# A change to a kernel

A Trainium2 kernel in raw Bass for eight cores. Each change is traced through the code before it is run; then its result is given, and at the end why.

## The inputs

The reference program's inputs, by name, type and shape, before any split over the cores:

~~~text
x: float32 [4, 512, 512]
ctx_1024: float32 [4, 512, 256]
g_xattn: float32 [2]
g_ffn: float32 [2]
L0_xattn_Wq: float32 [128, 256]
L0_xattn_bq: float32 [128]
L0_xattn_Wk: float32 [128, 256]
L0_xattn_bk: float32 [128]
L0_ffn_w_gate_up: float32 [4096, 512]
L0_ffn_w_down: float32 [512, 2048]
L1_xattn_Wq: float32 [512, 2048]
L1_xattn_Wk: float32 [256, 2048]
L1_xattn_Wv: float32 [256, 2048]
L1_xattn_Wo: float32 [2048, 512]
L1_xattn_gq: float32 [128]
L1_xattn_gk: float32 [128]
L1_ffn_gate_w: float32 [512, 8]
L1_ffn_w1: float32 [8, 512, 256]
L1_ffn_b1: float32 [8, 256]
L1_ffn_w2: float32 [8, 256, 512]
L1_ffn_b2: float32 [8, 512]
L1_ffn_shared_w1: float32 [512, 512]
L1_ffn_shared_b1: float32 [512]
L1_ffn_shared_w2: float32 [512, 512]
L1_ffn_shared_b2: float32 [512]
~~~

## The kernel

This version passes the check below. Parts that the changes do not touch are left out, as marked.

~~~python
from contextlib import ExitStack
import numpy as np
from concourse import mybir
F32 = mybir.dt.float32
F32R = mybir.dt.float32r
ALU = mybir.AluOpType
ACT = mybir.ActivationFunctionType
AX_X = mybir.AxisListType.X
CORES = 8
P = 128
B, S, D = 4, 512, 512
N = B * S // CORES
HALVES = S // N
T = N // P
SC = S // P
DC = D // P
CC = 256 // P
# ... lines 18 to 21 left out
H, HD = 16, 128
PAIRS = H // 2
QUADS = H // 4
E = 8
EXPERT_GROUPS = E + 2
EPS = 1e-5
TILE = 1024
# ... lines 29 to 42 stand in the diff
for _g in range(SWIGLU_GROUPS + 1):
    for _block in ([("g", _g), ("u", _g)] if _g < SWIGLU_GROUPS else []) + ([("d", _g - 1)] if _g else []):
        SWIGLU_ORDER += [_block] + SWIGLU_FILL.get(_block, [])
EVAC_ORDER = []
for _x in SWIGLU_ORDER:
    EVAC_ORDER.append(_x)
    if _x[0] in "gud" or (_x[0] == "K" and _x[2] == 3):
        EVAC_ORDER.append(("split", _x[:2]))
for _n in range(len(EVAC_ORDER) - 1, -1, -1):
    if EVAC_ORDER[_n][0] == "split":
        _m = _n + 1
# ... lines 54 to 61 stand in the diff
KV_BANK = HEAD_BANKS + [2 + n % 2 for n in range(len(KV_TASKS) - len(HEAD_BANKS) - len(GAP_BANKS))] + GAP_BANKS
OUT_FIRST = {h: [(h - 1, t) for t in range(T)] for h in range(1, H)}
# ... lines 64 to 67 left out
QUERY_LEAD = 3
# ... lines 69 to 72 left out
ATTENTION_TILES = [("Wq", 1)] + [x for p in range(2, PAIRS) for x in (("Wq", p), ("Wo", p - 2))] + [
    ("Wo", PAIRS - 2), ("Wo", PAIRS - 1)]
EXPERT_TILES = [("w1", 0)] + [x for g in range(1, EXPERT_GROUPS) for x in (("w1", g), ("w2", g - 1))] + [
# ... lines 76 to 84 stand in the diff
    return OUT_ORDER.index((h, t)) + 1
def kv_at(task):
    return KV_TASKS.index(task)
def kv_done(n):
    return KV_BANK[:n + 1].count(KV_BANK[n])
def kv_count(kind, task):
    return [x[0] for x in KV_TASKS[:kv_at(task) + 1]].count(kind)
def three(nc, out, a_hi, a_lo, b_hi, b_lo, first, last):
    nc.tensor.matmul(out, a_hi, b_hi, start=first, stop=False)
    nc.tensor.matmul(out, a_hi, b_lo, start=False, stop=False)
    return nc.tensor.matmul(out, a_lo, b_hi, start=False, stop=last)
def expert_parts(g):
    return LAST_PARTS if g == EXPERT_GROUPS - 1 else [(t, slice(0, D)) for t in range(T)]
def f32(ap):
    return ap.bitcast(F32)
def build(nc, x_in, ctx_in, wa_in, wkv_in, wb_in, wc_in, wd_in, cols_in, gate_in, b2_in, out):
    ctx = ExitStack()
    with ctx:
        def sb(name, shape, dt=F32):
            return ctx.enter_context(nc.sbuf_tensor(name, shape, dt))
        def sem(name):
            return ctx.enter_context(nc.semaphore(name))
        X = sb("X", [P, T, D])
        XN = sb("XN", [P, T, D])
        P32 = XN
        RAW = sb("RAW", [P, RAW_SLOTS, TILE])
        SQ = sb("SQ", [P, 512])
        IDENT = sb("IDENT", [P, P])
        COLS = sb("COLS", [P, NCOL])
# ... lines 114 to 118 left out
        ONE = sb("ONE", [P, 2])
        WARM = sb("WARM", [P, 2])
        ST = sb("ST", [P, T, 6])
# ... lines 122 to 127 stand in the diff
        RSUM = sb("RSUM", [P, SC])
        NB = sb("NB", [P, T])
        SSK = sb("SSK", [P, SC, 4])
        RK = sb("RK", [P, SC, 4])
        VQ = sb("VQ", [P, 2 * T])
        SQ_Q = sb("SQ_Q", [P, 2 * HD])
        RQ = sb("RQ", [P, 2, 2, T])
        XTh = sb("XTh", [P, DC, N], F32R)
        XTl = sb("XTl", [P, DC, N], F32R)
        W_hi = sb("W_hi", [P, RING, TILE], F32R)
        W_lo = sb("W_lo", [P, RING, TILE], F32R)
        CP = sb("CTX_OR_PROBS", [P, 2, TILE], F32R)
        QH = sb("HIDDEN_OR_QUERIES", [P, 2, 512], F32R)
        KT = sb("KT", [P, H * 2 * S], F32R)
        V012 = sb("V012", [P, 3, 2, SC, 512], F32R)
        with nc.sbuf_tensor("WORK", [P, 4096], F32) as WORK:
            pass
        V3 = sb("V3", [P, 2, SC, 512], F32R)
        PS = ctx.enter_context(nc.psum_tensor("PS", [P, 8, 512], F32))
        CTh, CTl = (CP[:, k, :].rearrange("p (c n) -> p c n", c=CC) for k in range(2))
        PTh, PTl = (CP[:, k, :].rearrange("p (c n) -> p c n", c=SC) for k in range(2))
        K32 = WORK[:, 2048:4096].rearrange("p (t n) -> p t n", t=SC)
        def keys(h):
            return KT[:, 2 * S * h:2 * S * h + S], KT[:, 2 * S * h + S:2 * S * (h + 1)]
        def values(q):
# ... lines 153 to 159 stand in the diff
        ctx_hi, ctx_lo, wa_hi, wa_lo = (sem(n) for n in ("ctx_hi", "ctx_lo", "wa_hi", "wa_lo"))
# ... lines 161 to 176 stand in the diff
        lgt_mm, lgt, lg_mm, lg, gate_exp, gate_step, gates, gt_mm, gt_hi, gt_lo = (
            sem("d_" + n) for n in ("lgt_mm", "lgt", "lg_mm", "lg", "gate_exp", "gate_step", "gates", "gt_mm", "gt_hi", "gt_lo"))
# ... lines 179 to 200 left out
        def wait_tile(pe, tile):
            i = TILE_AT[tile]
            pe.wait_ge(w_lo[LO_ON_VECTOR[i]], lo_count(i))
# ... lines 204 to 209 left out
        def tile_lo(eng, ops, i):
            eng.wait_ge(w_hi, i + 1)
            ops.tensor_tensor(W_lo[:, i % RING, :], RAW[:, raw_of(i)[0], :], f32(W_hi[:, i % RING, :]),
                              ALU.subtract).then_inc(w_lo[LO_ON_VECTOR[i]], 1)
        def lo_after(eng, ops, tile):
            i = TILE_AT[tile] + RING
            if i < len(TILES) and LO_ON_VECTOR[i] == (ops is nc.vector):
                tile_lo(eng, ops, i)
        def tile_after(act, tile):
# ... lines 219 to 236 stand in the diff
                                    ALU.mult).then_inc(ln_xn, 1)
        def ln_transpose(pe, k, t):
            pe.wait_ge(ln_xn, T * k + t + 1)
            for c in range(DC):
                last = nc.tensor.transpose(PS[:, LN_BANKS[k][t], c * P:(c + 1) * P], XN[:, t, c * P:(c + 1) * P], IDENT[:, :])
            last.then_inc(ln_tr, 1)
# ... lines 243 to 245 left out
        def ln_hi_part(act, k, t):
            bank, hi, _ = ln_tile(k, t)
            act.wait_ge(ln_tr, T * k + t + 1)
            nc.scalar.activation(hi, bank, ACT.Copy).then_inc(ln_hi, 1)
        def ln_lo_part(dve, k, t):
            bank, hi, lo = ln_tile(k, t)
            dve.wait_ge(ln_hi, T * k + t + 1)
            nc.vector.tensor_tensor(lo, bank, f32(hi), ALU.subtract).then_inc(ln_lo, 1)
        def kv_tensor(pe, task):
            kind, q, t = task
            n = kv_at(task)
            bank = KV_BANK[n]
# ... lines 258 to 264 stand in the diff
                for c in range(SC):
# ... lines 266 to 277 stand in the diff
            n = kv_at(task)
# ... lines 279 to 303 stand in the diff
                nc.vector.scalar_tensor_tensor(kl, bank, GQK[:, 0:1], f32(kh), ALU.mult, ALU.subtract).then_inc(
                    kv_free[KV_BANK[n]], 1)
            else:
                vh, vl = values(q)
                dve.wait_ge(v_hi, kv_count("V", task))
# ... lines 309 to 316 stand in the diff
            pool.wait_ge(k_rms, n)
            k = K32[:, t, :].rearrange("p (h d) -> p h d", h=4)
            nc.gpsimd.tensor_tensor(k, k, RK[:, t, :].unsqueeze(2).to_broadcast([P, 4, HD]), ALU.mult).then_inc(k_norm, 1)
        AP32 = WORK[:, 0:2048].rearrange("p (t n) -> p t n", t=SC)
        APTh = KT[:, 8192:10240].rearrange("p (c m) -> p c m", c=SC)
        APTl = KT[:, 10240:12288].rearrange("p (c m) -> p c m", c=SC)
        QKh = KT[:, 12288:13312].rearrange("p (j n) -> p j n", j=2)
# ... lines 324 to 330 stand in the diff
            at = 2 * S * h
            return KT[:, at:at + N], KT[:, at + N:at + 2 * N]
# ... lines 333 to 340 left out
        BIAS = [COLS[:, COL_BQ:COL_BQ + 1], COLS[:, COL_BK:COL_BK + 1]]
        A_QK_BANK = [2, 3]
        GATE_BANK, UP_BANK = [6, 4], [7, 5]
        Q_BANK, O_BANK, S_BANK, T_BANK = 2, 3, 4, 6
        LG_BANK, GT_BANK, E1_BANK, E2_BANK = 0, 1, [2, 3], [4, 6]
        Q32 = SQ
        LOG = SQ[:, 0:16].rearrange("p (t e) -> p t e", t=T)
        RANK = SQ[:, 16:32].rearrange("p (t e) -> p t e", t=T)
        GATES = SQ[:, 32:50].rearrange("p (t e) -> p t e", t=T)
        GS = SQ[:, 50:66].rearrange("p (t e) -> p t e", t=T)
        LGT = XN[0:E, 1, 0:N]
        LMAX, GSUM = SQ[:, 66:68], SQ[:, 68:70]
        CMP, CEQ = (SQ[:, 192 + 128 * k:320 + 128 * k].rearrange("p (t e j) -> p t e j", t=T, e=E) for k in range(2))
# ... lines 354 to 367 stand in the diff
                    sp.dma_start(RAW[:, raw_of(i)[0], :], tile_source(tile)).then_inc(raw_ld[raw_of(i)[0]], 16)
                    if tile == ("Wq", 0):
                        sp.dma_start(GATE_RAW[:, :, :], gate_in).then_inc(gate_ld, 16)
# ... lines 371 to 376 left out
            def _(pool):
# ... lines 378 to 388 left out
                def tile_after(tile):
                    lo_after(pool, nc.gpsimd, tile)
                def query_rms(p):
                    pool.wait_ge(q_sq, T * (p + 1))
                    nc.gpsimd.tensor_scalar(VQ[:, :], VQ[:, :], HD * EPS, None, ALU.add).then_inc(vq, 1)
                    pool.wait_ge(vq, p + 1)
                    if p >= 2:
# ... lines 396 to 418 stand in the diff
                tile_after(("Wq", 0))
                tile_after(("V", 3))
                for h in range(H):
                    if h % 2 and h + 1 < H:
# ... lines 423 to 444 stand in the diff
                    nc.scalar.activation(AP32[:, t, :], PS[:, 4 + t, :], ACT.Exp, bias=NMAX[:, t:t + 1],
                                         accum_out=SUMS[:, t:t + 1]).then_inc(a_exp, 1)
                def attention_hi(c):
                    act.wait_ge(a_t_mm, c + 1)
# ... lines 449 to 486 stand in the diff
                        tile_after(act, g)
                    elif kind == "g":
# ... lines 489 to 495 left out
                    elif kind == "d":
                        if g + 1 < SWIGLU_GROUPS:
# ... lines 498 to 519 stand in the diff
                    act.wait_ge(pv_mm, h + 1)
                    nc.scalar.activation(head_parts(h)[0], PS[:, O_BANK, 0:N], ACT.Copy).then_inc(o_hi, 1)
# ... lines 522 to 524 left out
                    ln_hi_part(act, 2, t)
                kv_scalar(act, GAP_FILL[3])
# ... lines 527 to 532 stand in the diff
                nc.scalar.activation(WARM[:, 0:1], ONE[:, 0:1], ACT.Exp).then_inc(warm, 1)
                kv_scalar(act, GAP_FILL[6])
                tile_after(act, ("Wq", 0))
                exps(0, 0)
# ... lines 537 to 542 stand in the diff
                        head_hi(h - 1)
                    for j in range(2):
# ... lines 545 to 547 left out
                        nc.scalar.activation(CP[:, 0, 512 * j:512 * (j + 1)], PS[:, T_BANK + j, :], ACT.Copy).then_inc(c_t_hi, 1)
                    for tile in FIRST_RELEASES.get(h, []):
# ... lines 550 to 563 stand in the diff
                        split_queries(h // 2 + 1)
                    if h == 8:
# ... lines 566 to 602 left out
                        tile_after(act, ("w2", g - 1))
            @block.vector
            def _(dve):
# ... lines 606 to 610 left out
                for c in range(CC):
                    dve.wait_ge(ctx_hi, c + 1)
                    nc.vector.tensor_tensor(CTl[:, c, :], RAW[:, 0, c * S:(c + 1) * S], f32(CTh[:, c, :]),
                                            ALU.subtract).then_inc(ctx_lo, 1)
# ... lines 615 to 625 stand in the diff
                def attention_norm(t):
                    dve.wait_ge(a_exp, t + 1)
# ... lines 628 to 656 stand in the diff
                                                   ALU.add).then_inc(acc, 1)
                dve.wait_ge(tanh_done, 1)
# ... lines 659 to 682 stand in the diff
                    if block_ in late_keys:
                        continue
                    if kind == "split":
                        lo_after(dve, nc.vector, g)
# ... lines 687 to 695 stand in the diff
                        if g + 1 < SWIGLU_GROUPS:
                            hidden_lo(g + 1)
# ... lines 698 to 709 left out
                    ln_lo_part(dve, 2, t)
                for task in GAP_FILL[2:4]:
# ... lines 712 to 727 stand in the diff
                def maximum(h, t):
# ... lines 729 to 731 left out
                    dve.wait_ge(c_max, n)
                    if t == 0:
# ... lines 734 to 740 stand in the diff
                        n = T * h + t + 1
# ... lines 742 to 748 stand in the diff
                    nc.vector.tensor_tensor(CP[:, 1, half], PS[:, T_BANK + j, :], f32(CP[:, 0, half]),
                                            ALU.subtract).then_inc(c_t_lo, 1)
# ... lines 751 to 851 left out
            def _(pe):
# ... lines 853 to 857 left out
                for c in range(CC):
                    for sem_, value, w, rows in ((ctx_hi, c + 1, WAh, CTh), (wa_lo, 1, WAl, CTh), (ctx_lo, c + 1, WAh, CTl)):
# ... lines 860 to 862 left out
                        for j in range(2):
                            last = nc.tensor.matmul(PS[:, A_QK_BANK[j], :], w[:, c, j * P:(j + 1) * P], rows[:, c, :],
# ... lines 865 to 875 stand in the diff
                    kv_tensor(pe, ("V", 0, t))
# ... lines 877 to 882 left out
                kv_tensor(pe, ("V", 1, 0))
                kv_tensor(pe, ("V", 1, 1))
# ... lines 885 to 907 stand in the diff
                    kind, g = block_[:2]
# ... lines 909 to 913 left out
                    if kind == "d":
                        pe.wait_ge(h_lo, g + 1)
                        for t in range(T):
                            rows = slice(t * P, (t + 1) * P)
                            for i in range(IC):
                                last = three(nc, PS[:, t, :], Hh[:, i, rows], Hl[:, i, rows], wh[:, i * D:(i + 1) * D],
                                             wl[:, i * D:(i + 1) * D], g == 0 and i == 0, g == SWIGLU_GROUPS - 1 and i == IC - 1)
# ... lines 921 to 927 stand in the diff
                            w = slice(c * GCOLS + i * P, c * GCOLS + (i + 1) * P)
                            last = three(nc, PS[:, bank, i * N:(i + 1) * N], wh[:, w], wl[:, w], XTh[:, c, :], XTl[:, c, :],
# ... lines 930 to 936 left out
                    wait_tile(pe, ("Wq", p))
# ... lines 938 to 951 left out
                def scores(h):
                    kh, kl = keys(h)
# ... lines 954 to 960 stand in the diff
                    for j in range(2):
# ... lines 962 to 1034 left out
                    wait_tile(pe, ("w2", g))
# ... lines 1036 to 1095 left out
    w1, w2, b1 = ([shared[0], *experts, shared[1]] for experts, shared in (
        (a["L1_ffn_w1"], [a["L1_ffn_shared_w1"][:, s] for s in halves]),
        (a["L1_ffn_w2"], [a["L1_ffn_shared_w2"][s] for s in halves]),
        (a["L1_ffn_b1"], [a["L1_ffn_shared_b1"][s] for s in halves])))
# ... lines 1100 to 1119 left out
~~~

## The check

Each version is built for the chip and then run in the instruction-level simulator with its race detector on. The run must end, and the outputs must be finite and agree with the reference within bounds. A version can fail by a data race, a semaphore race, a deadlock, NaN or inf, wrong values, a read of memory that it has not written, or a refusal by the build. The simulator fills memory that was never written with NaN and refuses most reads of bytes that still belong to an earlier tile.

## Change 1, to the kernel above

~~~diff
--- before.py
+++ after.py
@@ -29,14 +29,15 @@
 COL_BQ, COL_BK, COL_GQ, COL_GK, COL_B1 = 4, 5, 6, 7, 8
 NCOL = COL_B1 + EXPERT_GROUPS * IC
 RAW_SLOTS, RING = 3, 4
-WARM_UP, KEEP_WARM = 7, (6, 5)
+WARM_UP, KEEP_WARM = 12, (6, 5)
 SWIGLU_FILL = {
+    ("g", 0): [("K", 0, 2)], ("u", 0): [("K", 0, 3)],
     ("u", 1): [("KT", 0, 0), ("KT", 0, 1)], ("d", 0): [("KT", 0, 2), ("KT", 0, 3)],
     ("g", 2): [("K", 1, 0), ("K", 1, 1)], ("u", 2): [("K", 1, 2), ("K", 1, 3)],
-    ("d", 2): [("KT", 1, 0), ("KT", 1, 1)], ("g", 4): [("KT", 1, 2), ("KT", 1, 3), ("K", 2, 0)],
-    ("u", 4): [("K", 2, 1), ("K", 2, 2)], ("d", 3): [("K", 2, 3)],
-    ("d", 4): [("KT", 2, 0), ("KT", 2, 1)], ("g", 6): [("KT", 2, 2), ("KT", 2, 3), ("K", 3, 0)],
-    ("u", 6): [("K", 3, 1), ("K", 3, 2)], ("d", 5): [("K", 3, 3)],
+    ("u", 3): [("KT", 1, 0), ("KT", 1, 1)], ("d", 2): [("KT", 1, 2), ("KT", 1, 3)],
+    ("g", 4): [("K", 2, 0), ("K", 2, 1)], ("u", 4): [("K", 2, 2), ("K", 2, 3)],
+    ("u", 5): [("KT", 2, 0), ("KT", 2, 1)], ("d", 4): [("KT", 2, 2), ("KT", 2, 3)],
+    ("g", 6): [("K", 3, 0), ("K", 3, 1)], ("u", 6): [("K", 3, 2), ("K", 3, 3)],
     ("d", 6): [("KT", 3, j) for j in range(4)],
 }
 SWIGLU_ORDER = []
@@ -54,8 +55,12 @@
         while _m < len(EVAC_ORDER) and EVAC_ORDER[_m][0] == "KT":
             _m += 1
         EVAC_ORDER.insert(_m - 1, EVAC_ORDER.pop(_n))
-HEAD_FILL = [("V", 0, t) for t in range(4)] + [("V", 1, t) for t in range(4)] + [("K", 0, t) for t in range(4)]
-HEAD_BANKS = [0, 1, 2, 3, 0, 1, 4, 5, 0, 1, 0, 1]
+for _block in (("g", 0), ("u", 0)):
+    EVAC_ORDER.remove(("split", _block))
+    EVAC_ORDER.insert(max(EVAC_ORDER.index(("split", _x)) for _x in (("K", 0), ("g", 0)) if ("split", _x) in EVAC_ORDER) + 1,
+                      ("split", _block))
+HEAD_FILL = [("V", 0, t) for t in range(4)] + [("V", 1, t) for t in range(4)] + [("K", 0, 0), ("K", 0, 1)]
+HEAD_BANKS = [0, 1, 2, 3, 0, 1, 2, 3, 0, 1]
 GAP_FILL = [("V", 2, t) for t in range(4)] + [("V", 3, t) for t in range(4)]
 KV_TASKS = [x for x in HEAD_FILL + SWIGLU_ORDER + GAP_FILL if x[0] in ("K", "KT", "V")]
 GAP_BANKS = [2, 3, 6, 7] + [2, 3, 6, 7, 3, 6, 7, 3]
@@ -76,9 +81,9 @@
     ("w2", EXPERT_GROUPS - 1)]
 LAST_PARTS = [(t, slice(0, D)) for t in range(T - 1)] + [(T - 1, slice(n * D // 2, (n + 1) * D // 2)) for n in range(2)]
 SWIGLU_TILES = [(x[0], x[1]) for x in SWIGLU_ORDER if x[0] in "gud" or (x[0] in ("K", "V") and x[2] == 3)]
-TILES = [("V", 0), ("V", 1), ("K", 0)] + SWIGLU_TILES + [("V", 2), ("Wq", 0), ("V", 3)] + ATTENTION_TILES + EXPERT_TILES
+TILES = [("V", 0), ("V", 1), ("K", 0)] + [x for x in SWIGLU_TILES if x != ("K", 0)] + [("V", 2), ("Wq", 0), ("V", 3)] + ATTENTION_TILES + EXPERT_TILES
 TILE_AT = {tile: i for i, tile in enumerate(TILES)}
-LO_ON_VECTOR = [tile[0] in ("g", "d", "w2") or tile in (("V", 0), ("K", 1), ("K", 2), ("V", 2)) for tile in TILES]
+LO_ON_VECTOR = [tile[0] in ("g", "d", "w2") and tile != ("g", 0) or tile in (("K", 1), ("K", 2), ("V", 2)) for tile in TILES]
 def lo_count(i):
     return LO_ON_VECTOR[:i + 1].count(LO_ON_VECTOR[i])
 def wo_count(h, t):
@@ -122,6 +127,7 @@
         MV = sb("MV", [P, T, 2])
         VE = sb("VE", [P, T])
         RSTD = sb("RSTD", [P, T])
+        SHIFT = sb("SHIFT", [P, T])
         NHALF = sb("NHALF", [P, 4 * SC])
         NMAX = sb("NMAX", [P, SC])
         SUMS = sb("SUMS", [P, SC])
@@ -153,7 +159,8 @@
             v = V012[:, q] if q < 3 else V3
             return v[:, 0], v[:, 1]
         warm = sem("warm")
-        setup, cols_ld, x_ld, tanh_done, gqk_done = (sem(n) for n in ("setup", "cols_ld", "x_ld", "tanh_done", "gqk_done"))
+        setup, cols_ld, tanh_done, gqk_done, ln_shift = (sem(n) for n in ("setup", "cols_ld", "tanh_done", "gqk_done", "ln_shift"))
+        x_ld = [sem(f"x_ld{t}") for t in range(T)]
         raw_ld = [sem(f"raw_ld{k}") for k in range(RAW_SLOTS)]
         w_hi, w_lo = sem("w_hi"), [sem("w_lo_pool"), sem("w_lo_vector")]
         ctx_ld = [sem(f"ctx_ld{c}") for c in range(CC)]
@@ -161,16 +168,15 @@
         ln_stat, ln_mv, ln_ve, ln_rstd, ln_xn, ln_tr, ln_hi, ln_lo = (
             sem("ln_" + n) for n in ("stat", "mv", "ve", "rstd", "xn", "tr", "hi", "lo"))
         kv_mm = sem("kv_mm")
-        kv_free = {bank: sem(f"kv_free{bank}") for bank in range(8)}
-        k_cp, k_sq, k_eps, k_rms, k_norm, v_hi, kt_hi = (
-            sem(n) for n in ("k_cp", "k_sq", "k_eps", "k_rms", "k_norm", "v_hi", "kt_hi"))
-        a_qk_mm, a_qk_hi, a_qk_lo, a_e_mm, a_max, a_exp, a_rsum, a_nrm, a_t_mm, a_t_hi, a_t_lo, a_o_mm, a_acc = (
-            sem("a_" + n) for n in ("qk_mm", "qk_hi", "qk_lo", "e_mm", "max", "exp", "rsum", "nrm", "t_mm", "t_hi", "t_lo",
+        kv_free = {bank: sem(f"kv_free{bank}") for bank in (0, 1, 2, 3, 6, 7)}
+        k_cp, k_pow, k_sum, k_eps, k_rms, k_norm, v_hi, kt_hi = (sem(n) for n in ("k_cp", "k_pow", "k_sum", "k_eps", "k_rms", "k_norm", "v_hi", "kt_hi"))
+        a_qk_mm, a_q_hi, a_k_hi, a_qk_lo, a_e_mm, a_max, a_exp, a_rsum, a_nrm, a_t_mm, a_t_hi, a_t_lo, a_o_mm, a_acc = (
+            sem("a_" + n) for n in ("qk_mm", "q_hi", "k_hi", "qk_lo", "e_mm", "max", "exp", "rsum", "nrm", "t_mm", "t_hi", "t_lo",
                                     "o_mm", "acc"))
         g_mm, u_mm, silu, h32, h_hi, h_lo, d_mm, b_acc = (
             sem("b_" + n) for n in ("g_mm", "u_mm", "silu", "h32", "h_hi", "h_lo", "d_mm", "acc"))
-        q_mm, q_cp, q_sq, qt_mm, q_hi, q_lo, vq, rq, s_mm, c_max, c_nb, c_exp, c_rsum, c_nrm, c_t_mm, c_t_hi, c_t_lo = (
-            sem("c_" + n) for n in ("q_mm", "q_cp", "q_sq", "qt_mm", "q_hi", "q_lo", "vq", "rq", "s_mm", "max", "nb", "exp", "rsum", "nrm",
+        q_mm, q_cp, q_pow, q_sq, qt_mm, q_hi, q_lo, vq, rq, s_mm, c_max, c_nb, c_exp, c_rsum, c_nrm, c_t_mm, c_t_hi, c_t_lo = (
+            sem("c_" + n) for n in ("q_mm", "q_cp", "q_pow", "q_sq", "qt_mm", "q_hi", "q_lo", "vq", "rq", "s_mm", "max", "nb", "exp", "rsum", "nrm",
                                     "t_mm", "t_hi", "t_lo"))
         pv_mm, o_hi, o_lo, wo_mm, c_acc = (sem("c_" + n) for n in ("pv_mm", "o_hi", "o_lo", "wo_mm", "acc"))
         gate_ld, gate_hi, gate_lo, b2_hi, b2_lo, tri = (sem("d_" + n) for n in ("gate_ld", "gate_hi", "gate_lo", "b2_hi", "b2_lo", "tri"))
@@ -219,18 +225,25 @@
             i = TILE_AT[tile] + RING
             if i < len(TILES):
                 tile_hi(act, i)
+        MIX_BANK = 4
         LN_BANKS = [[2, 3], [6, 7], [4, 5], [4, 5]]
-        MIX_BANK = 2
         def ln_stats(dve, k, t):
             nc.vector.bn_stats(ST[:, t, :], X[:, t, :]).then_inc(ln_stat, 1)
             dve.wait_ge(ln_stat, T * k + t + 1)
             nc.vector.bn_aggr(MV[:, t, :], ST[:, t, :]).then_inc(ln_mv, 1)
-        def ln_rsqrt(pool, k):
-            for t in range(T):
-                pool.wait_ge(ln_mv, T * k + t + 1)
-                nc.gpsimd.tensor_scalar(VE[:, t:t + 1], MV[:, t, 1:2], EPS, None, ALU.add).then_inc(ln_ve, 1)
-                pool.wait_ge(ln_ve, T * k + t + 1)
-                nc.gpsimd.tensor_tensor(RSTD[:, t:t + 1], VE[:, t:t + 1], NHALF[:, 0:1], ALU.pow).then_inc(ln_rstd, 1)
+        def ln_rsqrt(pool, k, t):
+            pool.wait_ge(ln_mv, T * k + t + 1)
+            nc.gpsimd.tensor_scalar(VE[:, t:t + 1], MV[:, t, 1:2], EPS, None, ALU.add).then_inc(ln_ve, 1)
+            pool.wait_ge(ln_ve, T * k + t + 1)
+            nc.gpsimd.tensor_tensor(RSTD[:, t:t + 1], VE[:, t:t + 1], NHALF[:, 0:1], ALU.pow).then_inc(ln_rstd, 1)
+        def ln_minus_mean(pool, t):
+            pool.wait_ge(ln_rstd, t + 1)
+            nc.gpsimd.tensor_scalar(SHIFT[:, t:t + 1], MV[:, t, 0:1], RSTD[:, t:t + 1], -1.0, ALU.mult,
+                                    ALU.mult).then_inc(ln_shift, 1)
+        def ln_scale_first(act, t):
+            act.wait_ge(ln_shift, t + 1)
+            nc.scalar.activation(XN[:, t, :], X[:, t, :], ACT.Identity, bias=SHIFT[:, t:t + 1],
+                                 scale=RSTD[:, t:t + 1]).then_inc(ln_xn, 1)
         def ln_scale(dve, k, t):
             dve.wait_ge(ln_rstd, T * k + t + 1)
             nc.vector.tensor_scalar(XN[:, t, :], X[:, t, :], MV[:, t, 0:1], RSTD[:, t:t + 1], ALU.subtract,
@@ -258,7 +271,7 @@
             if task in (("V", 0, 2), ("V", 0, 3)):
                 pe.wait_ge(a_qk_lo, 2)
             if task in (("V", 1, 2), ("V", 1, 3)):
-                pe.wait_ge(a_t_lo, t - 1)
+                pe.wait_ge(ln_lo, t - 1)
             if kv_done(n) > 1:
                 pe.wait_ge(kv_free[bank], kv_done(n) - 1)
             if kind == "KT":
@@ -266,12 +279,15 @@
                     pe.wait_ge(k_norm, SC * q + c + 1)
                     last = nc.tensor.transpose(PS[:, bank, c * P:(c + 1) * P], K32[:, c, t * HD:(t + 1) * HD], IDENT[:, :])
             else:
-                wait_tile(pe, (kind, q))
                 wh, wl = parts((kind, q))
-                for c in range(CC):
-                    rows = slice(t * P, (t + 1) * P)
-                    last = three(nc, PS[:, bank, :], CTh[:, c, rows], CTl[:, c, rows], wh[:, c * 512:(c + 1) * 512],
-                                 wl[:, c * 512:(c + 1) * 512], c == 0, c == CC - 1)
+                rows = slice(t * P, (t + 1) * P)
+                pe.wait_ge(w_hi, TILE_AT[(kind, q)] + 1)
+                for x, w in ((CTh, wh), (CTl, wh), (CTh, wl)):
+                    if w is wl:
+                        wait_tile(pe, (kind, q))
+                    for c in range(CC):
+                        last = nc.tensor.matmul(PS[:, bank, :], x[:, c, rows], w[:, c * 512:(c + 1) * 512],
+                                                start=c == 0 and x is CTh and w is wh, stop=c == CC - 1 and w is wl)
             last.then_inc(kv_mm, 1)
         def kv_scalar(act, task):
             kind, q, t = task
@@ -279,25 +295,26 @@
             act.wait_ge(kv_mm, n + 1)
             bank = PS[:, KV_BANK[n], :]
             if kind == "K":
-                if q:
-                    act.wait_ge(kt_hi, 4 * q)
-                nc.scalar.activation(K32[:, t, :], bank, ACT.Copy).then_inc(k_cp, 1)
-                act.wait_ge(k_cp, SC * q + t + 1)
-                nc.scalar.activation(bank, bank, ACT.Square).then_inc(k_sq, 1)
+                nc.scalar.activation(K32[:, t, :], bank, ACT.Copy).then_inc(kv_free[KV_BANK[n]], 1)
             elif kind == "KT":
                 nc.scalar.activation(keys(4 * q + t)[0], bank, ACT.Copy, scale=GQK[:, 0:1]).then_inc(kt_hi, 1)
             else:
                 nc.scalar.activation(values(q)[0][:, t, :], bank, ACT.Copy).then_inc(v_hi, 1)
+        def k_square(act, q, t):
+            at = kv_at(("K", q, t))
+            act.wait_ge(kv_free[KV_BANK[at]], kv_done(at))
+            if q or t:
+                act.wait_ge(k_sum, SC * q + t)
+            nc.scalar.activation(SQ[:, :], K32[:, t, :], ACT.Square).then_inc(k_pow, 1)
         def kv_vector(dve, task):
             kind, q, t = task
             n = kv_at(task)
             bank = PS[:, KV_BANK[n], :]
             if kind == "K":
-                dve.wait_ge(k_sq, SC * q + t + 1)
+                dve.wait_ge(k_pow, SC * q + t + 1)
                 if q:
                     dve.wait_ge(k_rms, SC * (q - 1) + t + 1)
-                nc.vector.tensor_reduce(SSK[:, t, :], bank.rearrange("p (h d) -> p h d", h=4), AX_X, ALU.add).then_inc(
-                    kv_free[KV_BANK[n]], 1)
+                nc.vector.tensor_reduce(SSK[:, t, :], SQ.rearrange("p (h d) -> p h d", h=4), AX_X, ALU.add).then_inc(k_sum, 1)
             elif kind == "KT":
                 kh, kl = keys(4 * q + t)
                 dve.wait_ge(kt_hi, kv_count("KT", task))
@@ -309,8 +326,7 @@
                 nc.vector.tensor_tensor(vl[:, t, :], bank, f32(vh[:, t, :]), ALU.subtract).then_inc(kv_free[KV_BANK[n]], 1)
         def k_scale(pool, q, t):
             n = SC * q + t + 1
-            at = kv_at(("K", q, t))
-            pool.wait_ge(kv_free[KV_BANK[at]], kv_done(at))
+            pool.wait_ge(k_sum, n)
             nc.gpsimd.tensor_scalar(SSK[:, t, :], SSK[:, t, :], HD * EPS, None, ALU.add).then_inc(k_eps, 1)
             pool.wait_ge(k_eps, n)
             nc.gpsimd.tensor_tensor(RK[:, t, :], SSK[:, t, :], NHALF[:, 0:4], ALU.pow).then_inc(k_rms, 1)
@@ -324,7 +340,7 @@
         QKl = KT[:, 13312:14336].rearrange("p (j n) -> p j n", j=2)
         WAh = KT[:, 14336:14848].rearrange("p (c n) -> p c n", c=CC)
         WAl = KT[:, 14848:15360].rearrange("p (c n) -> p c n", c=CC)
-        SIL, H32 = WORK[:, 0:512], WORK[:, 512:1024]
+        SIL = WORK[:, 0:512]
         Hh, Hl = (QH[:, k, :].rearrange("p (i n) -> p i n", i=IC) for k in range(2))
         Qh, Ql = (QH[:, k, :].rearrange("p (h n) -> p h n", h=2) for k in range(2))
         def head_parts(h):
@@ -354,14 +370,16 @@
         with nc.Block() as block:
             @block.sync
             def _(sp):
-                sp.dma_start(RAW[:, 0, 0:S], ctx_in[:, 0:S]).then_inc(ctx_ld[0], 16)
                 sp.dma_start(RAW[:, 1, 0:512], wa_in).then_inc(raw_ld[1], 16)
-                sp.dma_start(RAW[:, 0, S:2 * S], ctx_in[:, S:2 * S]).then_inc(ctx_ld[1], 16)
+                for c in range(CC):
+                    sp.dma_start(RAW[:, 0, c * S:(c + 1) * S], ctx_in[:, c * S:(c + 1) * S]).then_inc(ctx_ld[c], 16)
+                sp.dma_start(COLS[:, :], cols_in).then_inc(cols_ld, 16)
                 for i, tile in enumerate(TILES):
                     if i == 1:
-                        sp.dma_start(X[:, :, :], x_in.rearrange("(t p) d -> p t d", p=P)).then_inc(x_ld, 16)
+                        sp.dma_start(X[:, 0, :], x_in[0:P, :]).then_inc(x_ld[0], 16)
                         sp.wait_ge(ctx_lo, CC)
                     if i == 2:
+                        sp.dma_start(X[:, 1, :], x_in[P:2 * P, :]).then_inc(x_ld[1], 16)
                         sp.wait_ge(wa_lo, 1)
                     if i >= RAW_SLOTS:
                         sp.wait_ge(w_lo[LO_ON_VECTOR[i - RAW_SLOTS]], lo_count(i - RAW_SLOTS))
@@ -396,23 +414,27 @@
                         pool.wait_ge(c_exp, T * 2 * (p - 1))
                     nc.gpsimd.tensor_tensor(RQ[:, p % 2].rearrange("p h t -> p (h t)"), VQ[:, :], NHALF[:, 0:2 * T],
                                             ALU.pow).then_inc(rq, 1)
+                tile_lo(pool, nc.gpsimd, 0)
+                ln_rsqrt(pool, 0, 0)
+                ln_minus_mean(pool, 0)
                 tile_lo(pool, nc.gpsimd, 1)
-                ln_rsqrt(pool, 0)
+                ln_rsqrt(pool, 0, 1)
+                ln_minus_mean(pool, 1)
                 tile_lo(pool, nc.gpsimd, 2)
+                ln_rsqrt(pool, 1, 0)
+                tile_lo(pool, nc.gpsimd, 3)
+                ln_rsqrt(pool, 1, 1)
                 tile_after(("V", 0))
-                ln_rsqrt(pool, 1)
-                tile_after(("V", 1))
                 k_scale(pool, 0, 0)
                 k_scale(pool, 0, 1)
-                tile_after(("K", 0))
-                k_scale(pool, 0, 2)
-                k_scale(pool, 0, 3)
+                tile_after(("V", 1))
                 for kind, *which in EVAC_ORDER:
                     if kind == "K":
                         k_scale(pool, *which)
                     elif kind == "split":
                         if which[0] == ("d", SWIGLU_GROUPS - 2):
-                            ln_rsqrt(pool, 2)
+                            for t in range(T):
+                                ln_rsqrt(pool, 2, t)
                         tile_after(which[0])
                 tile_after(("V", 2))
                 query_rms(0)
@@ -423,22 +445,21 @@
                         query_rms((h + 1) // 2)
                     for tile in FIRST_RELEASES.get(h, []) + SECOND_RELEASES.get(h, []):
                         tile_after(tile)
-                ln_rsqrt(pool, 3)
+                for t in range(T):
+                    ln_rsqrt(pool, 3, t)
                 tile_after(("Wo", PAIRS - 2))
                 tile_after(("Wo", PAIRS - 1))
                 for tile in EXPERT_TILES:
                     tile_after(tile)
             @block.scalar
             def _(act):
-                act.dma_start(COLS[:, :], cols_in).then_inc(cols_ld, 16)
                 for c in range(CC):
                     act.wait_ge(ctx_ld[c], 16)
                     nc.scalar.activation(CTh[:, c, :], RAW[:, 0, c * S:(c + 1) * S], ACT.Copy).then_inc(ctx_hi, 1)
                 act.wait_ge(cols_ld, 16)
                 nc.scalar.activation(TG[:, :], COLS[:, 0:4], ACT.Tanh).then_inc(tanh_done, 1)
-                for j in range(2):
-                    act.wait_ge(a_qk_mm, j + 1)
-                    nc.scalar.activation(QKh[:, j, :], PS[:, A_QK_BANK[j], :], ACT.Identity, bias=BIAS[j]).then_inc(a_qk_hi, 1)
+                act.wait_ge(a_qk_mm, 1)
+                nc.scalar.activation(QKh[:, 0, :], PS[:, A_QK_BANK[0], :], ACT.Identity, bias=BIAS[0]).then_inc(a_q_hi, 1)
                 tile_hi(act, 0)
                 def attention_exp(t):
                     act.wait_ge(a_max, t + 1)
@@ -449,38 +470,41 @@
                     nc.scalar.activation(APTh[:, c, :], PS[:, 4 + c, :], ACT.Copy).then_inc(a_t_hi, 1)
                 attention_exp(0)
                 attention_exp(1)
+                ln_scale_first(act, 0)
+                attention_exp(2)
+                kv_scalar(act, ("V", 0, 0))
+                attention_exp(3)
+                kv_scalar(act, ("V", 0, 1))
                 tile_hi(act, 1)
-                attention_exp(2)
-                attention_exp(3)
-                kv_scalar(act, ("V", 0, 0))
-                kv_scalar(act, ("V", 0, 1))
+                attention_hi(0)
+                kv_scalar(act, ("V", 0, 2))
+                attention_hi(1)
+                kv_scalar(act, ("V", 0, 3))
+                attention_hi(2)
+                attention_hi(3)
+                ln_scale_first(act, 1)
+                for t in range(T):
+                    ln_hi_part(act, 0, t)
                 tile_hi(act, 2)
-                kv_scalar(act, ("V", 0, 2))
-                kv_scalar(act, ("V", 0, 3))
-                for c in range(SC):
-                    attention_hi(c)
                 kv_scalar(act, ("V", 1, 0))
-                for t in range(T):
-                    ln_hi_part(act, 0, t)
                 kv_scalar(act, ("V", 1, 1))
                 tile_hi(act, 3)
                 tile_after(act, ("V", 0))
                 kv_scalar(act, ("V", 1, 2))
                 kv_scalar(act, ("V", 1, 3))
+                ln_hi_part(act, 1, 0)
+                kv_scalar(act, ("K", 0, 0))
+                ln_hi_part(act, 1, 1)
+                k_square(act, 0, 0)
+                kv_scalar(act, ("K", 0, 1))
+                k_square(act, 0, 1)
+                nc.scalar.activation(WARM[:, 0:1], ONE[:, 0:1], ACT.Silu).then_inc(warm, 1)
                 tile_after(act, ("V", 1))
-                kv_scalar(act, ("K", 0, 0))
-                kv_scalar(act, ("K", 0, 1))
-                ln_hi_part(act, 1, 0)
-                kv_scalar(act, ("K", 0, 2))
-                ln_hi_part(act, 1, 1)
-                kv_scalar(act, ("K", 0, 3))
-                nc.scalar.activation(WARM[:, 0:1], ONE[:, 0:1], ACT.Silu).then_inc(warm, 1)
-                tile_after(act, ("K", 0))
                 def hidden_hi(g):
                     act.wait_ge(h32, g + 1)
                     if g:
                         act.wait_ge(d_mm, T * g)
-                    nc.scalar.activation(QH[:, 0, :], H32, ACT.Copy).then_inc(h_hi, 1)
+                    nc.scalar.activation(QH[:, 0, :], PS[:, UP_BANK[g % 2], :], ACT.Copy).then_inc(h_hi, 1)
                 for block_ in EVAC_ORDER:
                     kind, g = block_[:2]
                     if kind == "split":
@@ -498,22 +522,28 @@
                             hidden_hi(g + 1)
                     else:
                         kv_scalar(act, block_)
+                        if kind == "K":
+                            k_square(act, *block_[1:])
                 def copy_queries(p, t):
                     act.wait_ge(q_mm, T * p + t + 1)
                     if p:
-                        act.wait_ge(q_sq, T * (p - 1) + t + 1)
+                        act.wait_ge(qt_mm, p)
                     pair = slice(t * 2 * HD, (t + 1) * 2 * HD)
                     nc.scalar.activation(Q32[:, pair], PS[:, Q_BANK, pair], ACT.Copy).then_inc(q_cp, 1)
+                def square_queries(p, t):
+                    act.wait_ge(q_cp, T * p + t + 1)
+                    if p or t:
+                        act.wait_ge(q_sq, T * p + t)
+                    pair = slice(t * 2 * HD, (t + 1) * 2 * HD)
+                    nc.scalar.activation(SQ_Q[:, :], Q32[:, pair], ACT.Square).then_inc(q_pow, 1)
                 def split_queries(p):
                     act.wait_ge(qt_mm, p + 1)
                     if p:
                         act.wait_ge(s_mm, T * 2 * p)
                     nc.scalar.activation(QH[:, 0, :], PS[:, Q_BANK, :], ACT.Copy).then_inc(q_hi, 1)
                 def exps(h, t):
-                    if h and t == 0:
-                        act.wait_ge(c_t_mm, 2 * h)
                     act.wait_ge(c_nb, T * h + t + 1)
-                    nc.scalar.activation(P32[:, t, :], PS[:, S_BANK + t, :], ACT.Exp, bias=NB[:, t:t + 1],
+                    nc.scalar.activation(PS[:, S_BANK + t, :], PS[:, S_BANK + t, :], ACT.Exp, bias=NB[:, t:t + 1],
                                          scale=RQ[:, h // 2 % 2, h % 2, t:t + 1],
                                          accum_out=SUMS[:, t:t + 1]).then_inc(c_exp, 1)
                 def head_hi(h):
@@ -527,6 +557,7 @@
                 tile_after(act, ("V", 2))
                 for t in range(T):
                     copy_queries(0, t)
+                    square_queries(0, t)
                     kv_scalar(act, GAP_FILL[4 + t])
                 split_queries(0)
                 act.wait_ge(warm, 1)
@@ -537,6 +568,7 @@
                 exps(0, 1)
                 kv_scalar(act, GAP_FILL[7])
                 copy_queries(1, 0)
+                square_queries(1, 0)
                 tile_after(act, ("V", 3))
                 for h in range(H):
                     if h:
@@ -550,14 +582,17 @@
                         tile_after(act, tile)
                     if h == 0:
                         copy_queries(1, 1)
+                        square_queries(1, 1)
                     if h + 1 < H:
                         exps(h + 1, 0)
                     if 0 < h < H - QUERY_LEAD and h % 2 == 0:
                         copy_queries((h + QUERY_LEAD) // 2, 1)
+                        square_queries((h + QUERY_LEAD) // 2, 1)
                     if h + 1 < H:
                         exps(h + 1, 1)
                     if h + QUERY_LEAD < H and h % 2:
                         copy_queries((h + QUERY_LEAD) // 2, 0)
+                        square_queries((h + QUERY_LEAD) // 2, 0)
                     for tile in SECOND_RELEASES.get(h, []):
                         tile_after(act, tile)
                     if h % 2 == 0 and h + 2 < H:
@@ -615,11 +650,12 @@
                 dve.wait_ge(cols_ld, 16)
                 nc.vector.tensor_scalar(GQK[:, :], COLS[:, COL_GQ:COL_GQ + 1], COLS[:, COL_GK:COL_GK + 1], float(np.sqrt(HD)),
                                         ALU.mult, ALU.mult).then_inc(gqk_done, 1)
-                for j in range(2):
-                    dve.wait_ge(a_qk_hi, j + 1)
+                dve.wait_ge(a_qk_mm, 2)
+                nc.vector.tensor_scalar(QKh[:, 1, :], PS[:, A_QK_BANK[1], :], BIAS[1], None, ALU.add).then_inc(a_k_hi, 1)
+                for j, done in ((0, a_q_hi), (1, a_k_hi)):
+                    dve.wait_ge(done, 1)
                     nc.vector.scalar_tensor_tensor(QKl[:, j, :], PS[:, A_QK_BANK[j], :], BIAS[j], f32(QKh[:, j, :]),
                                                    ALU.add, ALU.subtract).then_inc(a_qk_lo, 1)
-                tile_lo(dve, nc.vector, 0)
                 def attention_max(t):
                     dve.wait_ge(a_e_mm, t + 1)
                     nc.vector.tensor_reduce(NMAX[:, t:t + 1], PS[:, 4 + t, :], AX_X, ALU.max, negate=True).then_inc(a_max, 1)
@@ -628,29 +664,27 @@
                     nc.vector.reciprocal(RSUM[:, t:t + 1], SUMS[:, t:t + 1]).then_inc(a_rsum, 1)
                     dve.wait_ge(a_rsum, t + 1)
                     nc.vector.tensor_scalar(AP32[:, t, :], AP32[:, t, :], RSUM[:, t:t + 1], None, ALU.mult).then_inc(a_nrm, 1)
+                def attention_lo(c):
+                    dve.wait_ge(a_t_hi, c + 1)
+                    nc.vector.tensor_tensor(APTl[:, c, :], PS[:, 4 + c, :], f32(APTh[:, c, :]), ALU.subtract).then_inc(a_t_lo, 1)
                 for t in range(SC):
                     attention_max(t)
-                attention_norm(0)
-                attention_norm(1)
-                dve.wait_ge(x_ld, 16)
-                ln_stats(dve, 0, 0)
-                attention_norm(2)
+                    if t == 0:
+                        dve.wait_ge(x_ld[0], 16)
+                        ln_stats(dve, 0, 0)
+                for t in range(3):
+                    attention_norm(t)
+                kv_vector(dve, ("V", 0, 0))
                 attention_norm(3)
+                kv_vector(dve, ("V", 0, 1))
+                dve.wait_ge(x_ld[1], 16)
                 ln_stats(dve, 0, 1)
-                kv_vector(dve, ("V", 0, 0))
-                kv_vector(dve, ("V", 0, 1))
-                ln_scale(dve, 0, 0)
                 kv_vector(dve, ("V", 0, 2))
-                ln_scale(dve, 0, 1)
                 kv_vector(dve, ("V", 0, 3))
                 for c in range(SC):
-                    dve.wait_ge(a_t_hi, c + 1)
-                    nc.vector.tensor_tensor(APTl[:, c, :], PS[:, 4 + c, :], f32(APTh[:, c, :]), ALU.subtract).then_inc(a_t_lo, 1)
+                    attention_lo(c)
                 for t in range(T):
                     ln_lo_part(dve, 0, t)
-                kv_vector(dve, ("V", 1, 0))
-                kv_vector(dve, ("V", 1, 1))
-                tile_lo(dve, nc.vector, 3)
                 def residual(t, done, value, gate, acc, bank=0):
                     dve.wait_ge(done, value)
                     nc.vector.scalar_tensor_tensor(X[:, t, :], PS[:, bank + t, :], TG[:, gate:gate + 1], X[:, t, :], ALU.mult,
@@ -659,24 +693,24 @@
                 residual(0, a_o_mm, 1, 0, a_acc, MIX_BANK)
                 dve.wait_ge(a_acc, 1)
                 ln_stats(dve, 1, 0)
-                kv_vector(dve, ("V", 1, 2))
-                ln_scale(dve, 1, 0)
-                kv_vector(dve, ("V", 1, 3))
+                kv_vector(dve, ("V", 1, 0))
+                kv_vector(dve, ("V", 1, 1))
                 residual(1, a_o_mm, 2, 0, a_acc, MIX_BANK)
                 dve.wait_ge(a_acc, 2)
                 ln_stats(dve, 1, 1)
+                ln_scale(dve, 1, 0)
+                kv_vector(dve, ("V", 1, 2))
+                ln_scale(dve, 1, 1)
+                kv_vector(dve, ("V", 1, 3))
+                ln_lo_part(dve, 1, 0)
+                ln_lo_part(dve, 1, 1)
                 kv_vector(dve, ("K", 0, 0))
-                ln_scale(dve, 1, 1)
-                ln_lo_part(dve, 1, 0)
                 kv_vector(dve, ("K", 0, 1))
-                ln_lo_part(dve, 1, 1)
+                lo_after(dve, nc.vector, ("V", 0))
                 lo_after(dve, nc.vector, ("V", 1))
-                kv_vector(dve, ("K", 0, 2))
-                kv_vector(dve, ("K", 0, 3))
-                lo_after(dve, nc.vector, ("K", 0))
                 def hidden_lo(g):
                     dve.wait_ge(h_hi, g + 1)
-                    nc.vector.tensor_tensor(QH[:, 1, :], H32, f32(QH[:, 0, :]), ALU.subtract).then_inc(h_lo, 1)
+                    nc.vector.tensor_tensor(QH[:, 1, :], PS[:, UP_BANK[g % 2], :], f32(QH[:, 0, :]), ALU.subtract).then_inc(h_lo, 1)
                 late_keys = [("KT", QUADS - 1, j) for j in (2, 3)]
                 for block_ in EVAC_ORDER:
                     kind, g = block_[:2]
@@ -687,9 +721,8 @@
                     elif kind == "u":
                         dve.wait_ge(silu, g + 1)
                         dve.wait_ge(u_mm, g + 1)
-                        if g:
-                            dve.wait_ge(h_lo, g)
-                        nc.vector.tensor_tensor(H32, SIL, PS[:, UP_BANK[g % 2], :], ALU.mult).then_inc(h32, 1)
+                        up = PS[:, UP_BANK[g % 2], :]
+                        nc.vector.tensor_tensor(up, SIL, up, ALU.mult).then_inc(h32, 1)
                         if g == 0:
                             hidden_lo(0)
                     elif kind == "d":
@@ -712,16 +745,11 @@
                     kv_vector(dve, task)
                 def query_sums(p, t):
                     n = T * p + t
-                    dve.wait_ge(q_cp, n + 1)
+                    dve.wait_ge(q_pow, n + 1)
                     if p and t == 0:
                         dve.wait_ge(rq, p)
-                    if n:
-                        dve.wait_ge(q_sq, n)
-                    for j in range(2):
-                        q = Q32[:, (2 * t + j) * HD:(2 * t + j + 1) * HD]
-                        last = nc.vector.scalar_tensor_tensor(SQ_Q[:, j * HD:(j + 1) * HD], q, 1.0, q, ALU.mult, ALU.mult,
-                                                              accum_out=VQ[:, j * T + t:j * T + t + 1])
-                    last.then_inc(q_sq, 1)
+                    nc.vector.tensor_reduce(VQ.rearrange("p (j t) -> p t j", j=2)[:, t, :],
+                                            SQ_Q.rearrange("p (j d) -> p j d", j=2), AX_X, ALU.add).then_inc(q_sq, 1)
                 def queries_lo(p):
                     dve.wait_ge(q_hi, p + 1)
                     nc.vector.tensor_tensor(QH[:, 1, :], PS[:, Q_BANK, :], f32(QH[:, 0, :]), ALU.subtract).then_inc(q_lo, 1)
@@ -734,7 +762,7 @@
                         dve.wait_ge(rq, h // 2 + 1)
                     if h:
                         dve.wait_ge(c_exp, n - T)
-                    nc.vector.tensor_tensor(NB[:, t:t + 1], NMAX[:, t:t + 1], RQ[:, h // 2 % 2, h % 2, t:t + 1],
+                    nc.vector.tensor_scalar(NB[:, t:t + 1], NMAX[:, t:t + 1], RQ[:, h // 2 % 2, h % 2, t:t + 1], None,
                                             ALU.mult).then_inc(c_nb, 1)
                 def normalise(h):
                     for t in range(T):
@@ -742,7 +770,9 @@
                         dve.wait_ge(c_exp, n)
                         nc.vector.reciprocal(RSUM[:, t:t + 1], SUMS[:, t:t + 1]).then_inc(c_rsum, 1)
                         dve.wait_ge(c_rsum, n)
-                        nc.vector.tensor_scalar(P32[:, t, :], P32[:, t, :], RSUM[:, t:t + 1], None, ALU.mult).then_inc(c_nrm, 1)
+                        if h and t == 0:
+                            dve.wait_ge(c_t_mm, 2 * h)
+                        nc.vector.tensor_scalar(P32[:, t, :], PS[:, S_BANK + t, :], RSUM[:, t:t + 1], None, ALU.mult).then_inc(c_nrm, 1)
                 def probs_lo(h, j):
                     half = slice(512 * j, 512 * (j + 1))
                     dve.wait_ge(c_t_hi, 2 * h + j + 1)
@@ -865,11 +895,14 @@
                                                     start=c == 0 and sem_ is ctx_hi, stop=c == CC - 1 and sem_ is ctx_lo)
                             if c == CC - 1 and sem_ is ctx_lo:
                                 last.then_inc(a_qk_mm, 1)
-                for sem_, value, q, k in ((a_qk_hi, 2, QKh, QKh), (a_qk_lo, 1, QKl, QKh), (a_qk_lo, 2, QKh, QKl)):
-                    pe.wait_ge(sem_, value)
+                for q, k in ((QKh, QKh), (QKl, QKh), (QKh, QKl)):
+                    if q is k:
+                        pe.wait_ge(a_q_hi, 1)
+                        pe.wait_ge(a_k_hi, 1)
+                    else:
+                        pe.wait_ge(a_qk_lo, 1 if q is QKl else 2)
                     for t in range(SC):
-                        last = nc.tensor.matmul(PS[:, 4 + t, :], q[:, 0, t * P:(t + 1) * P], k[:, 1, :], start=sem_ is a_qk_hi,
-                                                stop=k is QKl)
+                        last = nc.tensor.matmul(PS[:, 4 + t, :], q[:, 0, t * P:(t + 1) * P], k[:, 1, :], start=q is k, stop=k is QKl)
                         if k is QKl:
                             last.then_inc(a_e_mm, 1)
                 for t in range(SC):
@@ -885,23 +918,30 @@
                 for t in range(T):
                     pe.wait_ge(kv_free[LN_BANKS[0][t]], 1)
                     ln_transpose(pe, 0, t)
+                for t in range(T):
+                    rows = slice(t * P, (t + 1) * P)
+                    pe.wait_ge(ln_hi, t + 1)
+                    for x, a in ((XTh, APTh), (XTh, APTl), (XTl, APTh)):
+                        if x is XTl:
+                            pe.wait_ge(ln_lo, t + 1)
+                        for c in range(DC):
+                            if t == 0 and a is APTh and x is XTh:
+                                pe.wait_ge(a_t_hi, c + 1)
+                            if t == 0 and c == 0 and a is APTh and x is XTh:
+                                pe.wait_ge(a_t_lo, 1)
+                            if t == 1 and c == 0 and a is APTh and x is XTh:
+                                pe.wait_ge(a_t_lo, 2)
+                            if t == 0 and a is APTl:
+                                pe.wait_ge(a_t_lo, c + 1)
+                            last = nc.tensor.matmul(PS[:, MIX_BANK + t, :], x[:, c, rows], a[:, c, :],
+                                                    start=c == 0 and x is XTh and a is APTh, stop=c == DC - 1 and x is XTl)
+                    last.then_inc(a_o_mm, 1)
                 kv_tensor(pe, ("V", 1, 2))
                 kv_tensor(pe, ("V", 1, 3))
-                for t in range(T):
-                    pe.wait_ge(ln_lo, t + 1)
-                    rows = slice(t * P, (t + 1) * P)
-                    for c in range(DC):
-                        if t == 0:
-                            pe.wait_ge(a_t_lo, c + 1)
-                        last = three(nc, PS[:, MIX_BANK + t, :], XTh[:, c, rows], XTl[:, c, rows], APTh[:, c, :], APTl[:, c, :],
-                                     c == 0, c == DC - 1)
-                    last.then_inc(a_o_mm, 1)
-                kv_tensor(pe, ("K", 0, 0))
-                kv_tensor(pe, ("K", 0, 1))
-                ln_transpose(pe, 1, 0)
-                kv_tensor(pe, ("K", 0, 2))
-                ln_transpose(pe, 1, 1)
-                kv_tensor(pe, ("K", 0, 3))
+                for bank in range(T):
+                    pe.wait_ge(a_t_lo, SC)
+                    ln_transpose(pe, 1, bank)
+                    kv_tensor(pe, ("K", 0, bank))
                 pe.wait_ge(ln_lo, T * 2)
                 pe.wait_ge(a_acc, T)
                 for block_ in SWIGLU_ORDER:
@@ -921,7 +961,7 @@
                             last.then_inc(d_mm, 1)
                         continue
                     if g >= 2:
-                        pe.wait_ge(silu if kind == "g" else h32, g - 1)
+                        pe.wait_ge(silu if kind == "g" else h_lo, g - 1)
                     bank = (GATE_BANK if kind == "g" else UP_BANK)[g % 2]
                     for i in range(IC):
                         for c in range(DC):
@@ -954,7 +994,7 @@
                     pe.wait_ge(q_lo, h // 2 + 1)
                     for t in range(T):
                         if h:
-                            pe.wait_ge(c_exp, T * (h - 1) + t + 1)
+                            pe.wait_ge(c_nrm, T * (h - 1) + t + 1)
                         rows = slice(t * P, (t + 1) * P)
                         three(nc, PS[:, S_BANK + t, :], Qh[:, h % 2, rows], Ql[:, h % 2, rows], kh, kl, True, True).then_inc(s_mm, 1)
                 def probs_t(h):
~~~

### Trace

1. The diff, hunk by hunk.
- WARM_UP goes from 7 to 12. SWIGLU_FILL is re-laid, so K(0,2) and K(0,3) now follow g0 and u0.
- EVAC_ORDER: the splits of g0 and u0 move. HEAD_FILL and HEAD_BANKS shrink to 10 tasks on banks 0-3.
- TILES drops the duplicate K0. Low parts of V0 and g0 go to the pool.
- New: SHIFT, x_ld[2], ln_shift, k_pow, k_sum, a_q_hi, a_k_hi, q_pow. kv_free loses banks 4 and 5.
- MIX_BANK becomes 4. The first LN scale moves to ScalarE.
- kv_tensor reorders its products. K squares go to SQ.
- QKh[:,1] is made on VectorE. DMAs are reordered.
- H32 is removed; the hidden product stays in the up bank.
- Query squares move to ScalarE (SQ_Q). Exps are written back into the score bank, and normalise reads PSUM and writes P32.
- The PE order of mix, V1, LN1 and K0 changes.

2. Tasks and banks. There are 48 KV tasks: 10 head, 12 gap, so 26 between, on banks 2 and 3. Gap banks are 2, 3, 6, 7. No task uses 4 or 5, so the smaller `kv_free` has every key; `LN_BANKS[0]` asks only for 2 and 3. HEAD_FILL order V0, V1, K00, K01 matches the PE issue order, so `kv_mm` counts match.

3. Tiles. V0 0, V1 1, K0 2, g0 3, u0 4, g1 5, u1 6, d0 7, g2 8, u2 9, K1 10, d1 11. EVAC starts g0, K02, u0, K03, split K0, split g0, split u0, g1. The releases give tiles 6, 7, 8 in ascending order, which `w_hi` needs. Is u0's slot free when tile 8's high part is written? PE issues u0 before K03, matmuls complete in program order by the Trainium skill's TensorE page, and ScalarE has waited for K03's `kv_mm`. Closed. K1 and K2 each reuse the slot of the u tile four places earlier (u1, u3), which PE has left by then.

4. Low parts. Pool does 0, 1, 2, 3, then tile 4 after V0; `lo_after(dve, ..., ("V", 0))` is a no-op since tile 4 is u0. Tile 5 (g1) is done by VectorE. No tile is done twice or missed.

5. Head on ScalarE, VectorE and PE. VectorE takes max 0, `x_ld[0]`, stats, max 1-3, norm 0-2, V00, norm 3, V01. ScalarE takes exp 0, 1, `ln_scale_first(act, 0)`, exp 2, V00, exp 3, V01, tile_hi(1). Norm 2 needs exp 2; V00's low part needs `v_hi` 1, given before exp 3; norm 3 needs exp 3. Pool needs only `w_hi` 1 and `ln_mv` 1 before `ln_shift` 1. Is there a cycle through `tile_lo(pool, 1)`? It needs `w_hi` 2, after V01, which needs only tile 0. No cycle. `x_ld[1]` is issued after the `ctx_lo` wait, which is long met.

6. QK. VectorE writes QKh[:,1] from bank 3 after `a_qk_mm` 2; ScalarE works on bank 2. PE waits both `a_q_hi` and `a_k_hi`. VectorE reads bank 2 only after `a_q_hi`. V(0,2) and V(0,3) still wait `a_qk_lo` 2 before writing banks 2 and 3.

7. LN0 and mix. Transposes go to banks 2 and 3 after `kv_free` 1. Mix t=0 writes bank 4 after `a_t_lo` 1, t=1 writes bank 5 after `a_t_lo` 2. APTh[c] is covered by `a_t_hi`, APTl[c] by `a_t_lo` c+1, XTl by `ln_lo` t+1. Each bank gets one start, on c=0 of the first product. V(1,2) and V(1,3) overwrite banks 2 and 3 after `ln_lo` 1 and 2. LN1 transposes to 6 and 7 follow `a_t_lo` 4.
MV and RSTD are rewritten for k=1 only after residual, which follows a_o_mm, ln_tr and ln_xn, hence the ScalarE read.

8. LN1 and K0. VectorE: residual 0, V10, V11, residual 1, ln_scale(1,0), V12, ln_scale(1,1), V13, ln_lo, K00, K01. ScalarE: V12, V13, ln_hi(1,0), K00, ln_hi(1,1), square 00, K01, square 01. Square 01 needs `k_sum` 1, which needs ln_lo(1,1), which needs ln_hi(1,1), already issued. `ln_xn` 4 needs V12's `v_hi`, also earlier. No cycle.

9. K32 and SQ. The `kt_hi` wait is gone: can K(q,t) overwrite K32 while PE transposes KT(q-1)? All four KT(q-1) precede K(q) in SWIGLU_ORDER (KT00-03 before K10, KT10-13 before K20), and K's `kv_mm` completes after them. Closed. The previous square's read of K32 is ended by k_sum to k_norm, which KT waits for. SQ is rewritten after `k_sum`. `Q32 = SQ` is first written after `q_mm`, behind KT3 on PE, which waited `k_norm` 16.
kv_free now has two incrementing engines, but each bank's next matmul waits for the preceding free, so a count has one source.

10. Hidden. `tensor_tensor(up, SIL, up, ...)` has one PSUM input and a 4-byte PSUM output, legal by the Trainium skill's PSUM page. The bank is read by ScalarE after `h32` and by VectorE after `h_hi`. PE rewrites it after `h_lo` g-1, which is group g-2. d6 waits `h_lo` 7 before KT3 uses banks 6 and 7. MIX banks 4 and 5 are free for g1 after `a_acc` T. With K02 now between g0 and u0, ScalarE must not wait for h32 of group 0 before K02; the line placing hidden_hi(0) is left out.

11. Queries. copy(p) waits `qt_mm` p; split_queries(p-1) has already waited for that in ScalarE order, e.g. split(1) at h=0 before copy(2,0) at h=1. Square waits `q_sq` T·p+t, so SQ_Q is free. VQ column j*T+t equals `[:, t, j]` in the new view, and two results fit it.

12. Attention exps. S_BANK is 4, so banks 4 and 5, which gap tasks do not touch (O_BANK is 3). Order: s_mm, max, nb, exp in place, c_exp, normalise, c_nrm, next scores. SUMS is rewritten only after c_nrm of the head before, through s_mm and c_nb. P32 is guarded by `c_t_mm` 2h in normalise, counted as in the removed wait. For h=0, XN's LN2 transposes precede scores(0) on PE.
Does VectorE issue maximum(h+1) before normalise(h)? That would cycle with `c_nrm`; the loop is left out. ScalarE's printed order takes head h's transposes before exps(h+1), which fits normalise first.

13. Weighing. No printed line yields a race, a cycle or an illegal operand. The riskiest new access is the in-place exp in the score bank, closed by `pe.wait_ge(c_nrm, T * (h - 1) + t + 1)`. What remains open is the order in the omitted VectorE head loop and the place of hidden_hi(0); neither shows a fault. The forecast is a pass.

Verdict before the run: it passes the check (chance of passing: 78 in 100).

### Result

The version passed the check.

## Why change 1 passed

A near version deadlocked:

~~~text
DeadlockException: Deadlock detected!
simulate(): machine quiescent with 55 timeline(s) still parked — deadlock:
  core 0 I-1398: parked on SemWait { wait: SyncWait { sync_type: semaphore, id: 111, ant_name: Some("w_hi"), wait_mode: sem_ge_imm, wait_value: Some(8), wait_reg: None }, receive_overhead_ns: 7 }
  core 0 I-2523: parked on SemWait { wait: SyncWait { sync_type: semaphore, id: 112, ant_name: Some("w_lo_pool"), wait_mode: sem_ge_imm, wait_value: Some(6), wait_reg: None }, receive_overhead_ns: 29 }
~~~

From that version to this one:

~~~diff
--- before.py
+++ after.py
@@ -56,4 +56,8 @@
             _m += 1
         EVAC_ORDER.insert(_m - 1, EVAC_ORDER.pop(_n))
+for _block in (("g", 0), ("u", 0)):
+    EVAC_ORDER.remove(("split", _block))
+    EVAC_ORDER.insert(max(EVAC_ORDER.index(("split", _x)) for _x in (("K", 0), ("g", 0)) if ("split", _x) in EVAC_ORDER) + 1,
+                      ("split", _block))
 HEAD_FILL = [("V", 0, t) for t in range(4)] + [("V", 1, t) for t in range(4)] + [("K", 0, 0), ("K", 0, 1)]
 HEAD_BANKS = [0, 1, 2, 3, 0, 1, 2, 3, 0, 1]
~~~

The place where the near version broke was the order of weight-tile releases. With K(0,2) and K(0,3) moved behind g0 and u0, `("K", 0)` is finished after g0 and u0, yet it is tile 2 while they are tiles 3 and 4. Their releases prepare tiles 6, 7 and 8. `w_hi` is one running count, and `eng.wait_ge(w_hi, i + 1)` means tile i only if high parts are made in ascending order. The loop with `EVAC_ORDER.remove(("split", _block))` gives split K0, split g0, split u0: 6, 7, 8. This rule comes from the code.

The near version lacks that loop, so split g0 comes first. Tile 7's high part brings `w_hi` only to 7, while VectorE's low part of tile 7 waits for 8: the first parked wait. VectorE thus never reaches K(0,2)'s `k_sum` or u0's `h32`. Pool waits for that `k_sum` before split K0, so tile 6's low part, the sixth on Pool, is never made: the parked `w_lo_pool` 6. What stops ScalarE before tile 8 raises `w_hi` to 8 is likely `hidden_hi(0)` waiting for `h32`; its call is not printed.

On a chip. No chip run of this version is shown, and a pass in the simulator leaves that open.

The trace in hindsight. The forecast was right. Step 3 decided it: it ran the new release order to tiles 6, 7 and 8 and named the need of `w_hi` for ascending order, the very thing the near version breaks. Step 13 named the in-place exp as the riskiest access, while the near run points to the release order. Steps 10 and 12 left two doubts because lines are left out: the place of `hidden_hi(0)` and the order of maximum and normalise. The pass settles in the simulator that neither stops this version.

To carry over. When a change makes a tile's last use later than that of higher-numbered tiles, list the releases on each engine in order and check that the tile numbers still rise wherever a single running count stands for "tile i is done".
